# A change to a kernel

A Trainium2 kernel in raw Bass. Each change is traced through the code before it is run; then its result is given, and at the end why.

## The reference

~~~python
import numpy as np
import jax
import jax.numpy as jnp
def _softmax(x, axis=-1):
    return jax.nn.softmax(x, axis=axis)
def _gelu(x):
    return jax.nn.gelu(x, approximate=True)
def _silu(x):
    return jax.nn.silu(x)
def _sigmoid(x):
    return jax.nn.sigmoid(x)
def _layernorm(x, axis=-1, eps=1e-05):
    m = jnp.mean(x, axis=axis, keepdims=True)
    v = jnp.var(x, axis=axis, keepdims=True)
    return (x - m) / jnp.sqrt(v + eps)
def _scatter_add(tgt, idx, src, axis=0):
    return tgt.at[idx].add(src)
def _segment_sum(src, seg, n):
    return jax.ops.segment_sum(src, seg, n)
kernel_name = 'mk_adj_resnorm_d1_adj_r2_7fc5fe'
def setup_inputs(seed: int=0):
    np.random.seed(seed)
    _w = jnp.asarray
    def _rec_inputs():
        import jax
        import jax.numpy as jnp
        _gk = jax.random.key(seed)
        x = -9.806e-05 + 1 * jax.random.normal(jax.random.fold_in(_gk, 1), (8192, 64), jnp.float32)
        _a = jax.random.bernoulli(jax.random.fold_in(_gk, 2), 0.000244141, (8192, 8192))
        _a = jnp.logical_or(_a, jnp.swapaxes(_a, -1, -2))
        _a = jnp.logical_or(_a, jnp.eye(8192, dtype=bool))
        adj = _a.astype(jnp.int32)
        return (x, adj)
    x, adj = _rec_inputs()
    def _L0_gnn_setup():
        import jax, jax.numpy as jnp
        import numpy as np
        N = 4096
        F_IN = 64
        F_OUT = 64
        NEG_SLOPE = 0.01
        MASK_FILL = -1000000000000.0
        key = jax.random.key(seed)
        k1, k2, k3, k4 = jax.random.split(key, 4)
        x = jax.random.normal(k1, (N, F_IN), dtype=jnp.float32)
        adj_matrix = jax.random.randint(k2, (N, N), 0, 2, dtype=jnp.int32)
        W = jax.random.normal(k3, (F_IN, F_OUT), dtype=jnp.float32) * (1.0 / np.sqrt(F_IN))
        a = jax.random.normal(k4, (2 * F_IN, 1), dtype=jnp.float32) * (1.0 / np.sqrt(2 * F_IN))
        return {'x': x, 'adj_matrix': adj_matrix, 'W': W, 'a': a}
    _L0_gnn_all = _L0_gnn_setup()
    _L0_gnn_in = {k: v for k, v in _L0_gnn_all.items() if k in ('W', 'a')}
    del _L0_gnn_all
    return {'x': x, 'adj': adj, 'L0_gnn_W': _L0_gnn_in['W'], 'L0_gnn_a': _L0_gnn_in['a']}
def reference(x, adj, L0_gnn_W, L0_gnn_a):
    import jax
    import jax.numpy as jnp
    def _L0_gnn_ref(x, adj_matrix, W, a):
        import jax, jax.numpy as jnp
        import numpy as np
        N = 4096
        F_IN = 64
        F_OUT = 64
        NEG_SLOPE = 0.01
        MASK_FILL = -1000000000000.0
        h = x @ W
        a1 = a[:F_OUT, 0]
        a2 = a[F_OUT:, 0]
        f1 = h @ a1
        f2 = h @ a2
        e = jax.nn.leaky_relu(f1[:, None] + f2[None, :], NEG_SLOPE)
        e = jnp.where(adj_matrix > 0, e, MASK_FILL)
        attention = jax.nn.softmax(e, axis=1)
        h_prime = attention @ h
        return jax.nn.elu(h_prime)
    x = _layernorm(x + _L0_gnn_ref(x, adj, L0_gnn_W, L0_gnn_a), axis=-1)
    return x
_drawn_inputs = setup_inputs
def setup_inputs(seed=0):
    import zlib
    import numpy as np
    out = dict(_drawn_inputs(seed))
    spreads = {}
    factors = {}
    for name, (base, spread) in spreads.items():
        noise = np.random.default_rng([zlib.crc32(name.encode()), seed]).standard_normal(out[name].shape)
        drawn = base * np.exp(spread * noise) if base else spread * noise
        out[name] = jnp.asarray(drawn.astype(out[name].dtype))
    for name, factor in factors.items():
        out[name] = (out[name] * factor).astype(out[name].dtype)
    return out
~~~

## The kernel

This version passes the check below.

~~~python
from contextlib import ExitStack
import numpy as np
import concourse.bass as bass
from concourse import mybir
P = 128
ALU = mybir.AluOpType
ACT = mybir.ActivationFunctionType
AX_X = mybir.AxisListType.X
F32, F16, BF16, I32, U32 = mybir.dt.float32, mybir.dt.float16, mybir.dt.bfloat16, mybir.dt.int32, mybir.dt.uint32
RMAX, RADD = bass.bass_isa.ReduceOp.max, bass.bass_isa.ReduceOp.add
SLOPE = 0.01
EPS = 1e-5
ROWS = 1024
T = ROWS // P
COLS = 1024
B = COLS // P
HALF = T // 2
SCALE = 128.0
BY = {"dve": (0, 4), "act": (1, 5, 6), "pool": (2, 3, 7)}
def gat_layer(nc, x, adj, W, a, out):
    N, F = x.shape
    S = N // ROWS
    NB = N // P
    CH = N // COLS
    PAIRS = CH // 2
    F1 = F + 1
    GC = 2 * F1
    PER_BANK = 512 // GC
    SPANS = [(k, min(k + PER_BANK, T)) for k in range(0, T, PER_BANK)]
    AB = len(SPANS)
    STEPS = 2 * B
    assert F == 64 and N % ROWS == 0 and CH % 2 == 0 and 2 * AB + 2 == 8
    x_tiles = x.rearrange("(s t p) f -> s p t f", p=P, t=T)
    out_tiles = out.rearrange("(s t p) f -> s p t f", p=P, t=T)
    adj_halves = adj.rearrange("(s h t p) (c w) -> s c h p t w", p=P, t=HALF, h=2, w=COLS)
    TINY = 2.0 ** -100
    RUN = 32
    assert NB // 2 * (P // RUN) == P
    LIMITS = (6.0, 448.0 ** 2, NB * F / 64.0, 2.0 ** 98)
    with ExitStack() as ctx:
        def sb(name, shape, dt):
            return ctx.enter_context(nc.sbuf_tensor(name, shape, dt))
        def sem(name):
            return ctx.enter_context(nc.semaphore(name))
        acc = ctx.enter_context(nc.psum_tensor("acc", [P, 2 * AB, 512], F32))
        turned = ctx.enter_context(nc.psum_tensor("turned", [P, 2, ROWS], BF16))
        ring = sb("ring", [P, 4, HALF, COLS], I32)
        marks = sb("marks", [P, 2, T, COLS], BF16)
        signs = sb("signs", [P, 4, ROWS], BF16)
        pos = sb("pos", [P, 4, ROWS], BF16)
        neg = sb("neg", [P, 4, ROWS], BF16)
        f1row = sb("f1row", [P, ROWS], F32)
        f1col = sb("f1col", [P, T], F32)
        parts = sb("parts", [P, NB, 2, GC], F16)
        h = sb("h", [P, NB, F1], F32)
        f12 = sb("f12", [P, NB, 2], F32)
        f2tiny = sb("f2tiny", [P, NB], F32)
        a_in = sb("a_in", [F, 2], F32)
        ident16 = sb("ident16", [P, P], BF16)
        zeros = sb("zeros", [P, P], BF16)
        ones = sb("ones", [P, P], F32)
        ab = sb("ab", [P, 2, NB, 1], F32)
        stat = sb("stat", [P, 1], F32)
        bound = sb("bound", [P, 4], F32)
        bounds = sb("bounds", [P, 4], F32)
        beyond = sb("beyond", [P, 2], F32)
        flag = sb("flag", [P, 1], I32)
        fmax = sb("fmax", [P, 3], F32)
        hcol = sb("hcol", [P, F1], F32)
        hsum = sb("hsum", [P, 1, F1], F32)
        sums = sb("sums", [P, 2, T, F1], F32)
        xin = sb("xin", [P, T, F], F32)
        dev = sb("dev", [P, T, F], F32)
        tiny = sb("tiny", [P, 6, T, 1], F32)
        x_all = sb("x_all", [P, RUN, 2, F], F32)
        wt2 = sb("wt2", [F, 2, F], F32)
        wblk = sb("wblk", [P, 2, F + 2], F32)
        w_in = sb("w_in", [P, F], F32)
        ident = sb("ident", [P, P], F32)
        q = sb("q", [P, 2, NB], F32)
        z = sb("z", [P, 2, NB], F32)
        wide = sums
        alone, recip, mean, var, rstd, work = (tiny[:, i] for i in range(6))
        xT = parts[:].rearrange("p t k c -> p (t k c)")[:, 0:NB * F * 2].bitcast(F32)
        x_loaded, w_loaded, a_loaded = sem("x_loaded"), sem("w_loaded"), sem("a_loaded")
        adj_loaded = [sem(f"adj_loaded{i}") for i in range(4)]
        marked = {e: sem(f"marked_{e}") for e in ("dve", "act", "pool")}
        consts_ready, w_placed = sem("consts_ready"), sem("w_placed")
        product_made = sem("product_made")
        product_taken = {"dve": sem("product_taken_dve"), "act": sem("product_taken_act")}
        stat_ready, fmax_ready, shift_ready = sem("stat_ready"), sem("fmax_ready"), sem("shift_ready")
        q_ready, q_scaled, z_ready, ab_ready = sem("q_ready"), sem("q_scaled"), sem("z_ready"), sem("ab_ready")
        parts_ready = {kind: sem(f"parts_ready{kind}") for kind in range(2)}
        f1col_ready, f1row_made, f1row_taken = sem("f1col_ready"), sem("f1row_made"), sem("f1row_taken")
        f2tiny_ready, squares_ready = sem("f2tiny_ready"), sem("squares_ready")
        hcol_ready, hsum_ready = sem("hcol_ready"), sem("hsum_ready")
        turned_done, signs_made = sem("turned_done"), sem("signs_made")
        edges_made, main_done = sem("edges_made"), sem("main_done")
        acc_taken, agg_ready, recip_ready = sem("acc_taken"), sem("agg_ready"), sem("recip_ready")
        xin_loaded, below_ready, exp_ready = sem("xin_loaded"), sem("below_ready"), sem("exp_ready")
        y_ready, var_ready, seed_ready = sem("y_ready"), sem("var_ready"), sem("seed_ready")
        out_ready, dev_free = sem("out_ready"), sem("dev_free")
        last_below, last_exp, last_out = sem("last_below"), sem("last_exp"), sem("last_out")
        bound_ready, bounds_ready, flag_ready = sem("bound_ready"), sem("bounds_ready"), sem("flag_ready")
        g_adj_loaded, g_x_loaded, g_stored, g_row_made, g_row_taken = (
            sem(n) for n in ("g_adj_loaded", "g_x_loaded", "g_stored", "g_row_made", "g_row_taken"))
        g_scored, g_masked, g_weighted, g_turns, g_copied, g_added = (
            sem(n) for n in ("g_scored", "g_masked", "g_weighted", "g_turns", "g_copied", "g_added"))
        g_below_ready, g_exp_ready, g_var_ready, g_root_ready, g_out_ready, g_dve_own, g_act_own = (
            sem(n) for n in ("g_below_ready", "g_exp_ready", "g_var_ready", "g_root_ready", "g_out_ready",
                             "g_dve_own", "g_act_own"))
        dve_own, act_own, pool_own = sem("dve_own"), sem("act_own"), sem("pool_own")
        var_chain, high_taken = sem("var_chain"), sem("high_taken")
        passed = {nc.sync: sem("passed_sync"), nc.scalar: sem("passed_scalar"), nc.vector: sem("passed_vector"),
                  nc.gpsimd: sem("passed_gpsimd"), nc.tensor: sem("passed_tensor")}
        def hold(eng, signal, value):
            eng.wait_ge(signal, value).then_inc(passed[eng], 1)
        def at(kind, k):
            return acc[:, AB * kind + k // PER_BANK, GC * (k % PER_BANK):GC * (k % PER_BANK + 1)]
        products = [("wt", 0), ("wa", 0)] + [("xt", g) for g in range(NB // 8)] \
            + [("h", g) for g in range(4)] + [("f1", 0), ("f1", 1)] + [("h", g) for g in range(4, NB // 4)]
        number = {p: n for n, p in enumerate(products)}
        BANKS = 2 * AB
        def taken(eng, n):
            eng.wait_ge(product_taken["act" if n % 2 else "dve"], n // 2 + 1)
        def take_products(eng, engine, copy):
            for n, (what, g) in enumerate(products):
                if ("act" if n % 2 else "dve") != engine:
                    continue
                bank = acc[:, n % BANKS]
                eng.wait_ge(product_made, n + 1)
                if what == "wt":
                    copy(wt2[:, 0], bank[0:F, 0:F])
                    last = copy(wt2[:, 1], bank[0:F, 0:F])
                elif what == "wa":
                    for r in range(2):
                        rows = slice(F * r, F * r + F)
                        last = copy(wblk[rows, r, F:F + 2], bank[rows, 0:2])
                elif what == "xt":
                    last = copy(xT.rearrange("p (u b i) -> p i b u", b=P // RUN, i=RUN)[:, 4 * g:4 * g + 4],
                                bank.rearrange("p (i b u) -> p i b u", i=4, b=P // RUN))
                elif what == "h":
                    rows = bank[:, 0:4 * (F + 2)].rearrange("p (t f) -> p t f", f=F + 2)
                    copy(h[:, 4 * g:4 * g + 4, 0:F], rows[:, :, 0:F])
                    last = copy(f12[:, 4 * g:4 * g + 4, :], rows[:, :, F:F + 2])
                else:
                    last = copy(f1row[:, 512 * g:512 * (g + 1)], bank)
                last.then_inc(product_taken[engine], 1)
                yield what, g
        def edges_marked(eng, chunks, tiles=0):
            for name, ks in BY.items():
                count = chunks * len(ks) + sum(k < tiles for k in ks)
                if not (isinstance(count, int) and count == 0):
                    hold(eng, marked[name], count)
        def may_mark(eng, s, c, k):
            hold(eng, adj_loaded[2 * (c % 2) + k // HALF], (s * CH + c - c % 2) * 8 + 16)
            if not (isinstance(s, int) and s == 0 and c < 2):
                hold(eng, turned_done, (s * CH + c - 1) * B)
        def tile_of(c, k):
            return ring[:, 2 * (c % 2) + k // HALF, k % HALF], marks[:, c % 2, k]
        def over_supers(eng, one):
            one(0, True, False)
            with eng.Fori(1, S - 1) as s:
                one(s, False, False)
            one(S - 1, False, True)
        def weigh(e, link, kind, c):
            blocks = slice(B * c, B * c + B)
            w = q[:, kind, blocks].rearrange("p (t o) -> p t o", o=1).to_broadcast([P, B, F1])
            high, low = parts[:, blocks, kind, 0:F1], parts[:, blocks, kind, F1:GC]
            link(e.tensor_tensor(wide[:, kind], h[:, blocks], w, ALU.mult))
            link(e.tensor_copy(high, wide[:, kind]))
            return e.tensor_tensor(low, wide[:, kind], high, ALU.subtract)
        def aggregate(e, link, s):
            for kind in range(2):
                last = e.tensor_tensor(sums[:, kind], sums[:, kind],
                                       ab[:, kind, bass.ds(s * T, T)].to_broadcast([P, T, F1]), ALU.mult)
            link(last)
            link(e.tensor_tensor(sums[:, 0], sums[:, 0], sums[:, 1], ALU.add))
            link(e.tensor_scalar(alone, sums[:, 0, :, F:F1], 0.0, None, ALU.is_le))
            link(e.tensor_tensor(sums[:, 1], hsum[:].to_broadcast([P, T, F1]), alone.to_broadcast([P, T, F1]), ALU.mult))
            return e.tensor_tensor(sums[:, 0], sums[:, 0], sums[:, 1], ALU.add)
        def average(e, link):
            link(e.tensor_tensor(num, num, recip.to_broadcast([P, T, F]), ALU.mult))
            return e.tensor_scalar(below, num, 0.0, None, ALU.min)
        def above(e, link):
            link(e.tensor_scalar(num, num, 0.0, -1.0, ALU.max, ALU.add))
            link(e.tensor_tensor(xin[:], xin[:], num, ALU.add))
        def spread(link):
            link(nc.vector.tensor_reduce(mean, xin[:], AX_X, ALU.add))
            link(nc.vector.tensor_scalar(mean, mean, -1.0 / F, None, ALU.mult))
            link(nc.vector.tensor_tensor(dev[:], xin[:], mean.to_broadcast([P, T, F]), ALU.add))
            link(nc.vector.tensor_tensor(below, dev[:], dev[:], ALU.mult))
            link(nc.vector.tensor_reduce(var, below, AX_X, ALU.add))
            return seed(link, var, rstd)
        def seed(link, v, r):
            link(nc.vector.tensor_scalar(v, v, 1.0 / F, EPS, ALU.mult, ALU.add))
            link(nc.vector.tensor_scalar(r.bitcast(I32), v.bitcast(I32), 1, None, ALU.logical_shift_right))
            return nc.vector.tensor_scalar(r.bitcast(I32), r.bitcast(I32), -1.0, float(0x5F3759DF), ALU.mult, ALU.add)
        def newton(e, link, v, r, t):
            for _ in range(3):
                link(e.tensor_tensor(t, r, r, ALU.mult))
                link(e.tensor_tensor(t, t, v, ALU.mult))
                link(e.tensor_scalar(t, t, -0.5, 1.5, ALU.mult, ALU.add))
                link(e.tensor_tensor(r, r, t, ALU.mult))
        def normed(e):
            return e.tensor_tensor(dev[:], dev[:], rstd.to_broadcast([P, T, F]), ALU.mult)
        halves = ring[:].rearrange("p (a b) t w -> p a (b t w)", a=2)
        g_adj, g_scores = halves[:, 0], halves[:, 1].bitcast(F32)
        g_f2row = marks[:].rearrange("p a t w -> p (a t w)").bitcast(F32)
        g_mask = pos[:].rearrange("p a w -> p (a w)").bitcast(F32)
        g_turned = neg[:].rearrange("p a w -> p (a w)").bitcast(F32).rearrange("p (g w) -> p g w", g=4)
        g_h, g_below, g_sq, g_dev, g_x = sums[:, 0, 0, 0:F], sums[:, 0, 1, 0:F], sums[:, 0, 2, 0:F], dev[:, 0], xin[:, 0]
        g_max, g_sum, g_recip, g_mean, g_var, g_root, g_rstd = (sums[:, 1, i, 0:1] for i in range(7))
        num, below = sums[:, 0, :, 0:F], sums[:, 1, :, 0:F]
        def where_needed(eng, general):
            eng.wait_ge(flag_ready, 1)
            with eng.If(eng.value_load(flag[0:1, 0:1], min_val=0, max_val=1) > 0):
                general()
        block = ctx.enter_context(nc.Block())
        @block.sync
        def _(sp):
            def load(s, c):
                for half in range(2):
                    edges_marked(sp, s * CH + c - 2, (half + 1) * HALF)
                    src = adj_halves[bass.ds(s, 1), c, half].rearrange("s p t w -> p (s t) w")
                    sp.dma_start(ring[:, 2 * (c % 2) + half], src).then_inc(adj_loaded[2 * (c % 2) + half], 16)
            def rows_in(s):
                if not (isinstance(s, int) and s == 0):
                    hold(sp, out_ready, s)
                sp.dma_start(xin[:], x_tiles[bass.ds(s, 1)].rearrange("s p t f -> p (s t) f")).then_inc(xin_loaded, 16)
            for b in range(P // RUN):
                for e in range(2):
                    src = x.rearrange("(u e b i) f -> b e u i f", e=2, b=P // RUN, i=RUN)[b, e]
                    sp.dma_start(x_all[NB // 2 * b:NB // 2 * (b + 1), :, e], src).then_inc(x_loaded, 16)
            for c in range(2):
                for half in range(2):
                    sp.dma_start(ring[:, 2 * c + half], adj_halves[0, c, half]).then_inc(adj_loaded[2 * c + half], 16)
            def one(s, first, last):
                for c in range(CH):
                    if not first or c > 1:
                        load(s, c)
                    if c == 1 and not first:
                        rows_in(s - 1)
            over_supers(sp, one)
            rows_in(S - 1)
            sp.wait_ge(last_out, 1)
            sp.dma_start(out_tiles[S - 1], dev[:]).then_inc(dev_free, 16)
            sp.wait_ge(dev_free, 16 * (S + 1))
            def general():
                with sp.Fori(0, NB) as t:
                    sp.dma_start(g_adj, adj[bass.ds(t * P, P), :]).then_inc(g_adj_loaded, 16)
                    sp.dma_start(g_x, x[bass.ds(t * P, P), :]).then_inc(g_x_loaded, 16)
                    hold(sp, g_out_ready, t + 1)
                    sp.dma_start(out[bass.ds(t * P, P), :], g_dev).then_inc(g_stored, 16)
                    hold(sp, g_stored, t * 16 + 16)
            where_needed(sp, general)
        @block.gpsimd
        def _(pool):
            nc.gpsimd.memset(ident[:], 0.0).then_inc(pool_own, 1)
            pool.wait_ge(pool_own, 1)
            nc.gpsimd.affine_select(out=ident[:], in_=ident[:], compare_op=ALU.not_equal, fill=1.0, base=0,
                                    pattern=[[-1, P]], channel_multiplier=1).then_inc(pool_own, 1)
            pool.wait_ge(pool_own, 2)
            nc.gpsimd.tensor_copy(ident16[:], ident[:])
            nc.gpsimd.memset(wblk[:], 0.0)
            nc.gpsimd.memset(ones[:], 1.0)
            nc.gpsimd.memset(zeros[:].bitcast(F32), 0.0)
            nc.gpsimd.memset(h[:, :, F:F1], 1.0).then_inc(consts_ready, 1)
            def mark(s, c, tiles=BY["pool"]):
                for k in tiles:
                    may_mark(pool, s, c, k)
                    src, dst = tile_of(c, k)
                    nc.gpsimd.tensor_scalar(dst, src, 0, None, ALU.is_le).then_inc(marked["pool"], 1)
            def static_link(ins):
                own[0] += 1
                ins.then_inc(pool_own, 1)
                pool.wait_ge(pool_own, own[0])
            own = [2]
            mark(0, 0)
            mark(0, 1, BY["pool"][:2])
            pool.wait_ge(stat_ready, 1)
            nc.gpsimd.partition_all_reduce(fmax[:, 0:1], stat[:], P, RMAX).then_inc(fmax_ready, 1)
            pool.wait_ge(q_scaled, 1)
            pool.wait_ge(product_made, len(products))
            weigh(nc.gpsimd, static_link, 1, 0).then_inc(parts_ready[1], 1)
            mark(0, 1, BY["pool"][2:])
            LINKS = 4 + 1 + 2 + 12
            def one(s, first, last):
                count = [0]
                def link(ins):
                    count[0] += 1
                    ins.then_inc(pool_own, 1)
                    hold(pool, pool_own, (s - 1) * LINKS + (own[0] + count[0]))
                for c in range(CH):
                    if first and c + 1 < CH:
                        pool.wait_ge(parts_ready[1], c + 1)
                        weigh(nc.gpsimd, static_link, 1, c + 1).then_inc(parts_ready[1], 1)
                    if not (last and c == CH - 1) and not (first and c == 0):
                        mark(s + (c + 1) // CH, (c + 1) % CH)
                    if first and c == 3:
                        pool.wait_ge(bound_ready, 1)
                        pool.wait_ge(squares_ready, 1)
                        nc.gpsimd.partition_all_reduce(bounds[:], bound[:], P, RMAX).then_inc(bounds_ready, 1)
                    if first and c == 5:
                        pool.wait_ge(hcol_ready, 1)
                        nc.gpsimd.partition_all_reduce(hsum[:, 0], hcol[:], P, RADD).then_inc(hsum_ready, 1)
                    if first:
                        continue
                    if c == 0:
                        hold(pool, acc_taken, s * BANKS)
                        pool.wait_ge(ab_ready, 1)
                        pool.wait_ge(hsum_ready, 1)
                        aggregate(nc.gpsimd, link, s - 1).then_inc(agg_ready, 1)
                    if c == 2:
                        hold(pool, recip_ready, s)
                        average(nc.gpsimd, link).then_inc(below_ready, 1)
                        hold(pool, xin_loaded, s * 16)
                        above(nc.gpsimd, link)
                    if c == 4:
                        hold(pool, exp_ready, s)
                        nc.gpsimd.tensor_tensor(xin[:], xin[:], below, ALU.add).then_inc(y_ready, 1)
                    if c == 5:
                        hold(pool, seed_ready, s)
                        newton(nc.gpsimd, link, var, rstd, work)
                        normed(nc.gpsimd).then_inc(out_ready, 1)
                assert first or count[0] == LINKS
            over_supers(pool, one)
        @block.scalar
        def _(act):
            def copy(dst, src):
                return nc.scalar.copy(dst, src)
            act.dma_start(w_in[0:F, :], W).then_inc(w_loaded, 16)
            act.dma_start(w_in[F:2 * F, :], W).then_inc(w_loaded, 16)
            with nc.allow_non_contiguous_dma(reason="128 numbers"):
                act.dma_start(a_in[:, :], a.rearrange("(c f) o -> f (c o)", c=2)).then_inc(a_loaded, 16)
            act.wait_ge(consts_ready, 1)
            act.wait_ge(w_loaded, 32)
            for r in range(2):
                rows = slice(F * r, F * r + F)
                last = copy(wblk[rows, r, 0:F], w_in[rows, :])
            last.then_inc(w_placed, 1)
            def mark(s, c, k):
                may_mark(act, s, c, k)
                src, dst = tile_of(c, k)
                nc.scalar.activation(dst, src, ACT.Relu, bias=ones[:, 0:1], scale=-1.0).then_inc(marked["act"], 1)
            early = {("h", 1): (0, 1), ("h", 5): (0, 5), ("h", 7): (0, 6), ("h", 11): (1, 1)}
            for product in take_products(act, "act", copy):
                if product in early:
                    mark(0, *early[product])
            act.wait_ge(shift_ready, 1)
            nc.scalar.activation(q[:, 0], f12[:, :, 1], ACT.Exp, bias=fmax[:, 1:2])
            nc.scalar.activation(q[:, 1], f12[:, :, 1], ACT.Exp, bias=fmax[:, 2:3], scale=SLOPE).then_inc(q_ready, 1)
            act.wait_ge(z_ready, 1)
            nc.scalar.activation(ab[:, :, :, 0], z[:], ACT.Exp).then_inc(ab_ready, 1)
            act.wait_ge(ab_ready, 1).then_inc(dev_free, 16)
            mark(0, 1, 5)
            mark(0, 1, 6)
            act.wait_ge(f2tiny_ready, 1)
            for n in (number["f1", 0], number["f1", 1]):
                taken(act, n)
            def sign(s, jb):
                n = s * NB + jb
                if not (isinstance(s, int) and s == 0 and jb < 4):
                    hold(act, edges_made, n * 2 - 6)
                nc.scalar.activation(signs[:, jb % 4], f1row[:], ACT.Relu, bias=f2tiny[:, jb:jb + 1], scale=TINY) \
                    .then_inc(signs_made, 1)
            def next_f1(s):
                nc.scalar.copy(f1col[:], f12[:, bass.ds(s * T, T), 0:1].rearrange("p t o -> p (t o)")) \
                    .then_inc(f1col_ready, 1)
            def take_f1(s):
                hold(act, signs_made, s * NB)
                for b in range(2):
                    hold(act, f1row_made, (s - 1) * 2 + b + 1)
                    nc.scalar.copy(f1row[:, 512 * b:512 * (b + 1)], acc[:, b]).then_inc(f1row_taken, 1)
            def exp_below(s):
                act.wait_ge(below_ready, s + 1)
                nc.scalar.activation(below, below, ACT.Exp).then_inc(exp_ready, 1)
            def rows_out(s):
                hold(act, out_ready, s + 1)
                act.dma_start(out_tiles[bass.ds(s, 1)].rearrange("s p t f -> p (s t) f"), dev[:]).then_inc(dev_free, 16)
            ACT_AT = [1, 3, 5, 7][:len(BY["act"])]
            def one(s, first, last):
                if not first:
                    take_f1(s)
                    hold(act, f1row_taken, s * 2)
                for c in range(CH):
                    if c == 1 and first:
                        nc.scalar.activation(x_all[:].rearrange("p i e f -> p (i e) f"), h[:, :, 0:F], ACT.Square,
                                             accum_out=bound[:, 2:3]).then_inc(squares_ready, 1)
                    if c == 5 and not last:
                        next_f1(s + 1)
                    for i in range(B):
                        sign(s, c * B + i)
                        if i in ACT_AT and not (last and c == CH - 1) and not (first and c == 0):
                            mark(s + (c + 1) // CH, (c + 1) % CH, BY["act"][ACT_AT.index(i)])
                    if c == 3 and not first:
                        exp_below(s - 1)
                    if c == 6 and not first:
                        rows_out(s - 1)
            over_supers(act, one)
            act.wait_ge(last_below, 1)
            nc.scalar.activation(below, below, ACT.Exp).then_inc(last_exp, 1)
            def general():
                act.wait_ge(g_row_taken, NB // 4)
                with act.Fori(0, NB) as t:
                    hold(act, g_adj_loaded, t * 16 + 16)
                    nc.scalar.activation(g_scores, g_f2row, ACT.Identity, bias=f12[:, bass.ds(t, 1), 0:1]
                                         .rearrange("p t o -> p (t o)")).then_inc(g_scored, 1)
                    hold(act, g_masked, t + 1)
                    nc.scalar.activation(g_scores, g_scores, ACT.Exp, bias=g_max, accum_out=g_sum).then_inc(g_weighted, 1)
                    hold(act, g_below_ready, t + 1)
                    nc.scalar.activation(g_below, g_below, ACT.Exp).then_inc(g_exp_ready, 1)
            where_needed(act, general)
        @block.vector
        def _(dve):
            own = [0]
            def link(ins):
                own[0] += 1
                ins.then_inc(dve_own, 1)
                dve.wait_ge(dve_own, own[0])
            def copy(dst, src):
                return nc.vector.tensor_copy(dst, src)
            def mark(s, c, k):
                may_mark(dve, s, c, k)
                src, dst = tile_of(c, k)
                nc.vector.tensor_scalar(dst, src, 0, None, ALU.is_le).then_inc(marked["dve"], 1)
            early = {("h", 4): (0, 0), ("h", 8): (0, 4), ("h", 12): (1, 0)}
            for product in take_products(dve, "dve", copy):
                if product in early:
                    mark(0, *early[product])
                if product == ("h", NB // 4 - 2):
                    for g in (NB // 4 - 2, NB // 4 - 1):
                        taken(dve, number[("h", g)])
                    nc.vector.reduce_max(stat[:], f12[:, :, 1], AX_X).then_inc(stat_ready, 1)
                    nc.vector.tensor_scalar(f2tiny[:], f12[:, :, 1], TINY, None, ALU.mult).then_inc(f2tiny_ready, 1)
                    nc.vector.reduce_max(bound[:, 3:4], f12[:, :, 0], AX_X)
                    nc.vector.tensor_reduce(bound[:, 1:2], f12[:, :, 1], AX_X, ALU.min)
                    dve.wait_ge(stat_ready, 1)
                    link(nc.vector.tensor_copy(bound[:, 0:1], stat[:]))
                    nc.vector.tensor_scalar(bound[:, 1:2], bound[:, 1:2], -1.0, None, ALU.mult).then_inc(bound_ready, 1)
            dve.wait_ge(fmax_ready, 1)
            nc.vector.tensor_scalar(fmax[:, 1:2], fmax[:, 0:1], -1.0, None, ALU.mult)
            nc.vector.tensor_scalar(fmax[:, 2:3], fmax[:, 0:1], -SLOPE, None, ALU.mult).then_inc(shift_ready, 1)
            link(nc.vector.tensor_scalar(z[:, 0], f12[:, :, 0], fmax[:, 0:1], 1.0 - SLOPE, ALU.add, ALU.mult))
            link(nc.vector.tensor_scalar(z[:, 1], z[:, 0], -1.0, 0.0, ALU.mult, ALU.min))
            nc.vector.tensor_scalar(z[:, 0], z[:, 0], 0.0, None, ALU.min).then_inc(z_ready, 1)
            dve.wait_ge(q_ready, 1)
            nc.vector.tensor_scalar(q[:], q[:], SCALE, None, ALU.mult).then_inc(q_scaled, 1)
            dve.wait_ge(q_scaled, 1)
            dve.wait_ge(product_made, len(products))
            weigh(nc.vector, link, 0, 0).then_inc(parts_ready[0], 1)
            mark(0, 1, 4)
            def step(s, jb):
                n = s * NB + jb
                dve.wait_ge(turned_done, n + 1)
                dve.wait_ge(signs_made, n + 1)
                if not (isinstance(s, int) and s == 0 and jb < 4):
                    dve.wait_ge(main_done, n - 3)
                nc.vector.tensor_tensor(pos[:, jb % 4], signs[:, jb % 4], turned[:, jb % 2], ALU.is_gt) \
                    .then_inc(edges_made, 1)
                nc.vector.tensor_tensor(neg[:, jb % 4], signs[:, jb % 4], turned[:, jb % 2], ALU.is_equal) \
                    .then_inc(edges_made, 1)
            def take_sums(s):
                dve.wait_ge(main_done, s * NB + NB)
                banks = [(kind, b, k0, k1) for kind in range(2) for b, (k0, k1) in enumerate(SPANS)]
                for i in range(BANKS + 1):
                    if i < BANKS:
                        kind, b, k0, k1 = banks[i]
                        high = acc[:, i, 0:GC * (k1 - k0)].rearrange("p (k c) -> p k c", c=GC)[:, :, 0:F1]
                        copy(sums[:, kind, k0:k1], high).then_inc(high_taken, 1)
                    if i:
                        kind, b, k0, k1 = banks[i - 1]
                        low = acc[:, i - 1, 0:GC * (k1 - k0)].rearrange("p (k c) -> p k c", c=GC)[:, :, F1:GC]
                        dve.wait_ge(high_taken, s * BANKS + i)
                        nc.vector.tensor_tensor(sums[:, kind, k0:k1], sums[:, kind, k0:k1], low, ALU.add) \
                            .then_inc(acc_taken, 1)
            def reciprocal(s):
                dve.wait_ge(agg_ready, s + 1)
                nc.vector.reciprocal(recip, sums[:, 0, :, F:F1]).then_inc(recip_ready, 1)
            def linked(chain, value, ins):
                ins.then_inc(chain, 1)
                dve.wait_ge(chain, value)
            DVE_AT = [2, 5]
            def one(s, first, last):
                for c in range(CH):
                    if first and c + 1 < CH:
                        dve.wait_ge(parts_ready[0], c + 1)
                        weigh(nc.vector, link, 0, c + 1).then_inc(parts_ready[0], 1)
                    for i in range(B):
                        step(s, c * B + i)
                        if i in DVE_AT and not (last and c == CH - 1) and not (first and c == 0):
                            mark(s + (c + 1) // CH, (c + 1) % CH, BY["dve"][DVE_AT.index(i)])
                    if c == 4 and first:
                        nc.vector.tensor_reduce(hcol[:], h[:].rearrange("p t f -> p f t"), AX_X, ALU.add) \
                            .then_inc(hcol_ready, 1)
                    if c == 1 and not first:
                        reciprocal(s - 1)
                    if c == 4 and not first:
                        count = [0]
                        def in_loop(ins):
                            count[0] += 1
                            linked(var_chain, (s - 1) * 7 + count[0], ins)
                        dve.wait_ge(y_ready, s)
                        dve.wait_ge(dev_free, s * 16)
                        spread(in_loop).then_inc(seed_ready, 1)
                        assert count[0] == 7
                take_sums(s)
            over_supers(dve, one)
            dve.wait_ge(acc_taken, S * BANKS)
            dve.wait_ge(hsum_ready, 1)
            dve.wait_ge(ab_ready, 1)
            link(aggregate(nc.vector, link, S - 1))
            link(nc.vector.reciprocal(recip, sums[:, 0, :, F:F1]))
            average(nc.vector, link).then_inc(last_below, 1)
            dve.wait_ge(xin_loaded, S * 16)
            above(nc.vector, link)
            dve.wait_ge(last_exp, 1)
            link(nc.vector.tensor_tensor(xin[:], xin[:], below, ALU.add))
            dve.wait_ge(dev_free, S * 16)
            link(spread(link))
            newton(nc.vector, link, var, rstd, work)
            normed(nc.vector).then_inc(last_out, 1)
            dve.wait_ge(bounds_ready, 1)
            link(nc.vector.tensor_tensor(beyond[:, 0:1], bounds[:, 0:1], bounds[:, 1:2], ALU.add))
            link(nc.vector.tensor_scalar(beyond[:, 0:1], beyond[:, 0:1], LIMITS[0], None, ALU.is_le))
            link(nc.vector.tensor_scalar(beyond[:, 1:2], bounds[:, 2:3], LIMITS[1], None, ALU.is_le))
            link(nc.vector.tensor_tensor(beyond[:, 0:1], beyond[:, 0:1], beyond[:, 1:2], ALU.mult))
            link(nc.vector.tensor_scalar(beyond[:, 1:2], bounds[:, 2:3], LIMITS[2], None, ALU.is_ge))
            link(nc.vector.tensor_tensor(beyond[:, 0:1], beyond[:, 0:1], beyond[:, 1:2], ALU.mult))
            link(nc.vector.tensor_tensor(beyond[:, 1:2], bounds[:, 0:1], bounds[:, 3:4], ALU.max))
            link(nc.vector.tensor_scalar(beyond[:, 1:2], beyond[:, 1:2], LIMITS[3], None, ALU.is_le))
            link(nc.vector.tensor_tensor(beyond[:, 0:1], beyond[:, 0:1], beyond[:, 1:2], ALU.mult))
            nc.vector.tensor_scalar(flag[:], beyond[:, 0:1], 0.0, None, ALU.is_equal).then_inc(flag_ready, 1)
            def general():
                links = [0]
                def own(t, ins):
                    links[0] += 1
                    ins.then_inc(g_dve_own, 1)
                    dve.wait_ge(g_dve_own, t * OWN + links[0])
                for g in range(NB // 4):
                    dve.wait_ge(g_row_made, g + 1)
                    copy(g_f2row[:, 4 * P * g:4 * P * (g + 1)], acc[:, g % 4]).then_inc(g_row_taken, 1)
                QUARTER = N // 4
                OWN = 3 * 4 + 9 + 1 + 3 + 12
                with dve.Fori(0, NB) as t:
                    dve.wait_ge(g_adj_loaded, t * 16 + 16)
                    dve.wait_ge(g_x_loaded, t * 16 + 16)
                    dve.wait_ge(g_scored, t + 1)
                    for i in range(4):
                        span = slice(QUARTER * i, QUARTER * (i + 1))
                        own(t, nc.vector.scalar_tensor_tensor(g_scores[:, span], g_scores[:, span], SLOPE,
                                                                      g_scores[:, span], ALU.mult, ALU.max))
                        nc.vector.scalar_tensor_tensor(g_scores[:, span], g_adj[:, span], 0.0, g_scores[:, span],
                                                       ALU.is_gt, ALU.mult)
                        own(t, nc.vector.tensor_scalar(g_mask, g_adj[:, span], 0.0, -1e12, ALU.is_le, ALU.mult))
                        own(t, nc.vector.tensor_tensor(g_scores[:, span], g_scores[:, span], g_mask, ALU.add))
                    own(t, nc.vector.reduce_max(g_max, g_scores, AX_X))
                    nc.vector.tensor_scalar(g_max, g_max, -1.0, None, ALU.mult).then_inc(g_masked, 1)
                    for g in range(NB // 4):
                        dve.wait_ge(g_turns, t * (NB // 4) + (g + 1))
                        copy(g_turned[:, g % 4], acc[:, g % 4]).then_inc(g_copied, 1)
                    dve.wait_ge(g_added, t + 1)
                    own(t, nc.vector.reciprocal(g_recip, g_sum))
                    own(t, nc.vector.tensor_scalar(g_h, acc[:, 5, 0:F], g_recip, None, ALU.mult))
                    nc.vector.tensor_scalar(g_below, g_h, 0.0, None, ALU.min).then_inc(g_below_ready, 1)
                    own(t, nc.vector.tensor_scalar(g_h, g_h, 0.0, -1.0, ALU.max, ALU.add))
                    own(t, nc.vector.tensor_tensor(g_h, g_h, g_x, ALU.add))
                    dve.wait_ge(g_exp_ready, t + 1)
                    own(t, nc.vector.tensor_tensor(g_h, g_h, g_below, ALU.add))
                    own(t, nc.vector.reduce_sum(g_mean, g_h, AX_X))
                    own(t, nc.vector.tensor_scalar(g_mean, g_mean, -1.0 / F, None, ALU.mult))
                    own(t, nc.vector.tensor_scalar(g_dev, g_h, g_mean, None, ALU.add))
                    own(t, nc.vector.tensor_tensor(g_sq, g_dev, g_dev, ALU.mult))
                    own(t, nc.vector.reduce_sum(g_var, g_sq, AX_X))
                    own(t, seed(lambda ins: own(t, ins), g_var, g_rstd))
                    newton(nc.vector, lambda ins: own(t, ins), g_var, g_rstd, g_mean)
                    nc.vector.tensor_scalar(g_dev, g_dev, g_rstd, None, ALU.mult).then_inc(g_out_ready, 1)
            where_needed(dve, general)
        @block.tensor
        def _(pe):
            def spread_f1(b, col):
                for i in range(4):
                    last = nc.tensor.matmul(acc[:, b, P * i:P * i + P], col[:, i:i + 1].to_broadcast([P, P]), ident[:],
                                            start=True, stop=True)
                return last
            pe.wait_ge(consts_ready, 1)
            pe.wait_ge(w_loaded, 32)
            for n, (what, g) in enumerate(products):
                bank = acc[:, n % BANKS]
                if n >= BANKS:
                    taken(pe, n - BANKS)
                if what == "wt":
                    last = nc.tensor.transpose(bank[0:F, 0:F], w_in[0:F, :], ident[0:F, 0:F])
                elif what == "wa":
                    taken(pe, number[("wt", 0)])
                    pe.wait_ge(a_loaded, 16)
                    last = nc.tensor.matmul(bank[:, 0:2], wt2[:].rearrange("f r k -> f (r k)"), a_in[:, :],
                                            start=True, stop=True)
                elif what == "xt":
                    pe.wait_ge(x_loaded, 16 * 2 * (P // RUN))
                    for i in range(4):
                        u = 4 * g + i
                        last = nc.tensor.transpose(bank[:, P * i:P * i + P],
                                                   x_all[:, u].rearrange("p e f -> p (e f)"), ident[:])
                elif what == "h":
                    for i in range(RUN // 4):
                        taken(pe, number[("xt", i)])
                    taken(pe, number[("wa", 0)])
                    pe.wait_ge(w_placed, 1)
                    for i in range(2):
                        last = nc.tensor.matmul(bank[:, 2 * (F + 2) * i:2 * (F + 2) * (i + 1)], xT[:, P * (2 * g + i):P * (2 * g + i + 1)],
                                                wblk[:].rearrange("p r f -> p (r f)"), start=True, stop=True)
                else:
                    taken(pe, number[("h", g)])
                    last = spread_f1(n % BANKS, f12[:, 4 * g:4 * g + 4, 0:1].rearrange("p t o -> p (t o)"))
                last.then_inc(product_made, 1)
            for n in range(len(products) - BANKS, len(products)):
                taken(pe, n)
            def turn(slot, b, place):
                for k in range(T):
                    last = nc.tensor.transpose(turned[:, place, P * k:P * k + P], marks[:, slot, k, P * b:P * b + P],
                                               ident16[:])
                last.then_inc(turned_done, 1)
            def zero(b):
                nc.tensor.matmul(acc[:, b].rearrange("p (o c) -> p o c", c=P), zeros[:],
                                 zeros[:].rearrange("p (o c) -> p o c", o=1).to_broadcast([P, 4, P]), start=True, stop=True)
            for b in range(BANKS):
                zero(b)
            edges_marked(pe, 1)
            turn(0, 0, 0)
            turn(0, 1, 1)
            def pair(s, m, last):
                for i in range(STEPS):
                    if i % B == 0:
                        for kind in range(2):
                            pe.wait_ge(parts_ready[kind], m * 2 + (i // B + 1))
                    n = s * NB + (m * STEPS + i)
                    pe.wait_ge(edges_made, n * 2 + 2)
                    ahead = i + 2
                    if not (last and ahead >= STEPS):
                        if ahead % B == 0:
                            edges_marked(pe, s * CH + (m * 2 + (ahead // B + 1)))
                        turn(ahead // B % 2, ahead % B, i % 2)
                    for kind, edges in enumerate((pos, neg)):
                        weights = parts[:, bass.ds(m * STEPS + i, 1), kind].rearrange("p t c -> p (t c)")
                        for k in range(T):
                            ins = nc.tensor.matmul(at(kind, k), edges[:, i % 4, P * k:P * k + P], weights,
                                                   start=False, stop=True, skip_group_check=True)
                    ins.then_inc(main_done, 1)
            with pe.Fori(0, S - 1) as s:
                with pe.Fori(0, PAIRS) as m:
                    pair(s, m, False)
                pe.wait_ge(f1col_ready, s + 1)
                for b in range(BANKS):
                    pe.wait_ge(acc_taken, s * BANKS + (b + 1))
                    if b < 2:
                        spread_f1(b, f1col[:, 4 * b:4 * b + 4]).then_inc(f1row_made, 1)
                    else:
                        zero(b)
                for b in range(2):
                    pe.wait_ge(f1row_taken, s * 2 + (b + 1))
                    zero(b)
            with pe.Fori(0, PAIRS - 1) as m:
                pair(S - 1, m, False)
            pair(S - 1, PAIRS - 1, True)
            def general():
                for g in range(NB // 4):
                    if g >= 4:
                        pe.wait_ge(g_row_taken, g - 3)
                    for i in range(4):
                        last = nc.tensor.matmul(acc[:, g % 4, P * i:P * i + P],
                                                f12[:, 4 * g + i, 1:2].to_broadcast([P, P]), ident[:], start=True, stop=True)
                    last.then_inc(g_row_made, 1)
                pe.wait_ge(g_row_taken, NB // 4)
                def turn_weights(g):
                    for i in range(4):
                        last = nc.tensor.transpose(acc[:, g % 4, P * i:P * i + P],
                                                   g_scores[:, P * (4 * g + i):P * (4 * g + i + 1)], ident[:])
                    last.then_inc(g_turns, 1)
                with pe.Fori(0, NB) as t:
                    pe.wait_ge(g_weighted, t + 1)
                    turn_weights(0)
                    for g in range(NB // 4):
                        if g + 1 < NB // 4:
                            turn_weights(g + 1)
                        pe.wait_ge(g_copied, t * (NB // 4) + (g + 1))
                        for i in range(4):
                            last = nc.tensor.matmul(acc[:, 5, 0:F], g_turned[:, g % 4, P * i:P * i + P],
                                                    h[:, 4 * g + i, 0:F], start=(g == 0 and i == 0),
                                                    stop=(g == NB // 4 - 1 and i == 3))
                    last.then_inc(g_added, 1)
            where_needed(pe, general)
_INS = ["x", "adj", "L0_gnn_W", "L0_gnn_a"]
def kernel(**inputs):
    import numpy as _np
    import concourse.bacc as _bacc
    from concourse import mybir as _mybir
    from concourse.bass_utils import run_bass_kernel_spmd as _run
    nc = _bacc.Bacc("TRN2", target_bir_lowering=False, num_devices=1)
    arrays, args = {}, []
    for name in _INS:
        arr = _np.ascontiguousarray(inputs[name])
        arrays[f"in_{name}_dram"] = arr
        args.append(nc.dram_tensor(f"in_{name}_dram", arr.shape, _mybir.dt.from_np(arr.dtype), kind="ExternalInput").ap())
    out = nc.dram_tensor("out_0_dram", inputs["x"].shape, _mybir.dt.float32, kind="ExternalOutput").ap()
    gat_layer(nc, *args, out)
    return _run(nc, [arrays], core_ids=[0]).results[0]["out_0_dram"]
~~~

## The check

Each version is built for the chip and then run in the instruction-level simulator with its race detector on. The run must end, and the outputs must be finite and agree with the reference within bounds. A version can fail by a data race, a semaphore race, a deadlock, NaN or inf, wrong values, a read of memory that it has not written, or a refusal by the build. The simulator fills memory that was never written with NaN and refuses most reads of bytes that still belong to an earlier tile.

## Change 1, to the kernel above

~~~diff
--- before.py
+++ after.py
@@ -36,7 +36,7 @@
     TINY = 2.0 ** -100
     RUN = 32
     assert NB // 2 * (P // RUN) == P
-    LIMITS = (6.0, 448.0 ** 2, NB * F / 64.0, 2.0 ** 98)
+    LIMITS = (-6.0, 448.0 ** 2, NB * F / 64.0, 2.0 ** 98)
     with ExitStack() as ctx:
         def sb(name, shape, dt):
             return ctx.enter_context(nc.sbuf_tensor(name, shape, dt))
@@ -541,7 +541,7 @@
                     dve.wait_ge(g_row_made, g + 1)
                     copy(g_f2row[:, 4 * P * g:4 * P * (g + 1)], acc[:, g % 4]).then_inc(g_row_taken, 1)
                 QUARTER = N // 4
-                OWN = 3 * 4 + 9 + 1 + 3 + 12
+                OWN = 3 * 4 + 11 + 3 + 12
                 with dve.Fori(0, NB) as t:
                     dve.wait_ge(g_adj_loaded, t * 16 + 16)
                     dve.wait_ge(g_x_loaded, t * 16 + 16)
@@ -575,6 +575,7 @@
                     own(t, seed(lambda ins: own(t, ins), g_var, g_rstd))
                     newton(nc.vector, lambda ins: own(t, ins), g_var, g_rstd, g_mean)
                     nc.vector.tensor_scalar(g_dev, g_dev, g_rstd, None, ALU.mult).then_inc(g_out_ready, 1)
+                assert links[0] == OWN
             where_needed(dve, general)
         @block.tensor
         def _(pe):
~~~

### Trace

1. The hunks, in order.
   - `LIMITS[0]` goes from 6.0 to -6.0. It is read once, in the DVE test that feeds `beyond` and `flag`.
   - `OWN` goes from 12+9+1+3+12 = 37 to 12+11+3+12 = 38. It is the per-trip stride of waits on `g_dve_own`.
   - `assert links[0] == OWN` is added after the loop, a build-time check.

2. What does `LIMITS[0]` decide? `bounds[:, 0:1]` is max f2 and `bounds[:, 1:2]` is max of -f2, so their sum is the range of f2 and is at least 0. `is_le -6.0` gives 0, each later `ALU.mult` keeps 0, and `is_equal 0.0` sets `flag` to 1. The four `where_needed` engines therefore all enter `general()`, and its rows overwrite the fast path's. The general path now has to be right.

3. Does 38 match the `own` calls? Four quarters give 3 each: 12. Singles are reduce_max, reciprocal, g_h scale, max/add, add g_x, add g_below, sum, mean, dev, sq, var: 11. `seed` links twice and its return is owned: 3. `newton` gives 3×4 = 12. The total is 38, so the assert holds. Trip 0 waits 1..38, trip 1 39..76, trip 63 ends at 2432. The old 37 would have let trip t pass t increments early; the new stride is exact.

4. Is reused memory free on entry? `g_adj` and `g_scores` are ring halves of 8192 words; `g_f2row` is marks, 16384 bf16 = 8192 fp32; `g_mask` is pos, 2048 fp32 = `QUARTER`; `g_turned` is neg, 4×512. The last marks reach PE through `edges_marked`, then `main_done`, then DVE, then `last_out` and `flag_ready`. SP also waits `dev_free` 16*(S+1) = 144: 16 from ACT's start, 7×16 from `rows_out`, 16 from the last store. The earlier output stores have landed before general ones start.

5. Can the f2 row build collide? PE writes bank g%4; at g=4 it waits `g_row_taken` 1, at g=15 it waits 12, which is the copy of group 11 in the same bank. The broadcast column against `ident` puts f2[n] in every row. ACT and PE wait for 16 before going on.

6. Trip ordering on `g_scores`: ACT writes after `g_adj_loaded` t*16+16; DVE waits `g_scored`; ACT's Exp waits `g_masked`; PE waits `g_weighted`. Trip 1's load follows `g_stored` 16, after `g_out_ready` 1, after `g_added` 1, so PE has finished reading. The unlinked STT over `g_adj > 0` precedes the linked mask on the DVE queue, which the Trainium skill states is strict FIFO; the add waits for that mask's increment.

7. Can a transpose overwrite a bank still being copied? `turn_weights(g+1)` follows `g_copied` for group g-1, hence group g-3 in that bank is out. At g=15 nothing further turns; the wait for 16 clears all banks for the next trip. For `g_turned`, the DVE copy of group 4 needs `g_turns` 5; those transposes follow group 2's matmuls in PE order, and matmuls complete in program order by the Trainium skill, so group 0's reads are over.

8. Does the sum in bank 5 survive? Only (g=0, i=0) has `start=True`; the transposes' starts fall in banks 0 to 3, and the skill's zero region is one bank. DVE reads bank 5 after `g_added`; trip t+1 restarts it only after the next `g_weighted`, downstream of that read.

9. Are the values right? Leaky relu is max(0.01s, s); a masked entry becomes 0 - 1e12 and its exponential is 0; each row has a self edge. `g_sum` is rewritten by each accumulation, as `bound[:, 2:3]` is, never being preset. max(h,0)-1+x+exp(min(h,0)) is ELU plus x, then the layernorm with `seed` and three Newton steps. `h` tile t holds nodes 128t+p, matching `adj[bass.ds(t * P, P), :]`; only `h[..., 0:F]` enters.

10. Small buffers: `g_h`, `g_below`, `g_sq` are sums[0, 0..2], scalars sums[1, 0..6], disjoint. `g_mean` serves as Newton's work after `g_dev` has used it. ACT's Exp of `g_below` sits between `g_below_ready` and `g_exp_ready`. `g_dev` is rewritten only after the previous store, through the next loads.

11. Weighing: the limit forces the general path on every input, and the stride repair makes its DVE self-waits exact. The riskiest new access is DVE's chain on `g_dve_own` from trip 1 on, closed by `OWN` = 38 with the assert. No fault was found; the forecast is a pass through a slower path.

Verdict before the run: it passes the check (chance of passing: 88 in 100).

### Result

The version passed the check.

## Why change 1 passed

A near version failed with a data race:

~~~text
RaceCondition: Single-core race (core 0)
READ(ring) without proper synchronization with prior op WRITE(ring) which is DVE instruction #1492, but this READ is only synchronized with DVE instructions through #1491.
Prior Instruction I-3827 : DVE TensorScalarPtr wait:S[g_scored]>=R[DVE_tmp_3824] out=[dt.float32@ring_set+8192:[[16384, 128], [1, 2048]]] in=[dt.float32@ring_set+8192:[[16384, 128], [1, 2048]], 0.01, dt.float32@ring_set+8192:[[16384, 128], [1, 2048]]] op0=AluOpType.mult reverse0=False op1=AluOpType.max reverse1=False apply_transpose=False is_tensor_scalar_addr=False is_scalar_tensor_tensor=True is_tensor_tensor_scan=False negate_second_output=False  update:S[g_dve_own]++1
[cut]
~~~

From that version to this one:

~~~diff
--- before.py
+++ after.py
@@ -542,5 +542,5 @@
                     copy(g_f2row[:, 4 * P * g:4 * P * (g + 1)], acc[:, g % 4]).then_inc(g_row_taken, 1)
                 QUARTER = N // 4
-                OWN = 3 * 4 + 9 + 1 + 3 + 12
+                OWN = 3 * 4 + 11 + 3 + 12
                 with dve.Fori(0, NB) as t:
                     dve.wait_ge(g_adj_loaded, t * 16 + 16)
@@ -576,4 +576,5 @@
                     newton(nc.vector, lambda ins: own(t, ins), g_var, g_rstd, g_mean)
                     nc.vector.tensor_scalar(g_dev, g_dev, g_rstd, None, ALU.mult).then_inc(g_out_ready, 1)
+                assert links[0] == OWN
             where_needed(dve, general)
         @block.tensor
~~~

`LIMITS[0]` at -6.0 makes `beyond[:, 0:1]` 0 and `flag` 1, so the general loop decides every output row. It could most easily have broken in DVE's waits on itself: `dve.wait_ge(g_dve_own, t * OWN + links[0])`.

One trip gives 12 + 11 + 3 + 12 = 38 increments, so only a stride of 38 makes each wait name the instruction just issued. The rule comes from the code's own count.

The near version used 37. Trip 0 is exact, but the first wait of trip 1 asks for 38, which trip 0 already reached. The message shows the result: the prior writer is the first `scalar_tensor_tensor` of a quarter (`mult` by 0.01, `max`, updating `g_dve_own`), and the reader is synchronized only through #1491, not #1492. The reader is not printed; it is likely the next `scalar_tensor_tensor`, with `ALU.is_gt`, on the same 2048 words, likely in trip 1. `OWN` at 38 removes that gap; the assert only guards the count.

The kernel before the change also carries 37. What likely protected it there is `flag` at 0 on these inputs, so `general()` was skipped; the near version is that kernel with `LIMITS[0]` at -6.0, so with the flag at 1, and it raced. The Trainium skill says the DVE's drain does not make a same-engine read after write safe.

The trace in hindsight. The forecast was right. Step 3 decided it: 38 `own` increments a trip, trip 1 waiting 39 to 76, trip 63 ending at 2432, and the old stride falling t increments short. Step 2 supplied the reason the stride matters, since the general path always runs.



Step 9 rested on inference for `accum_out=g_sum` overwriting rather than adding; the result settles that for the simulator. Step 6 leaned on in-order DVE execution for the unlinked `is_gt` instruction before the linked mask; the race detector raised nothing there, which settles nothing about the chip.

To carry over. When a change makes a previously skipped looped path run, recount the semaphore increments of one trip against the stride in its waits; a stride one short is exact in trip 0 and too weak from trip 1.
